# A change to a kernel

A Trainium2 kernel in raw Bass. Each change is traced through the code before it is run; then its result is given, and at the end why.

## The inputs

The reference program's inputs, by name, type and shape:

~~~text
x: float32 [2, 256, 256]
ctx_1024: float32 [2, 4096, 256]
mask_1x1xSxS2_bk1: bool [1, 1, 256, 4096]
L0_xattn_w_q: float32 [256, 256]
L0_xattn_b_q: float32 [256]
L0_xattn_w_k: float32 [256, 256]
L0_xattn_b_k: float32 [256]
L0_xattn_w_v: float32 [256, 256]
L0_xattn_b_v: float32 [256]
L0_xattn_w_o: float32 [256, 256]
L0_xattn_b_o: float32 [256]
L0_attn_Wq: float32 [256, 256]
L0_attn_Wk: float32 [256, 256]
L0_attn_Wv: float32 [512, 256]
L0_attn_Wg: float32 [512, 256]
L0_attn_Wo: float32 [256, 512]
L0_attn_gnorm_w: float32 [128]
L0_ffn_gate_w: float32 [256, 8]
L0_ffn_gate_b: float32 [8]
L0_ffn_expert_w: float32 [8, 256, 256]
L0_ffn_expert_b: float32 [8, 256]
~~~

## The kernel

This version passes the check below. Parts that the changes do not touch are left out, as marked.

~~~python
from contextlib import ExitStack, contextmanager
import numpy as np
import concourse.bass as bass
from concourse import mybir
F32 = mybir.dt.float32
BF16 = mybir.dt.bfloat16
I32 = mybir.dt.int32
U8 = mybir.dt.uint8
U16 = mybir.dt.uint16
ALU = mybir.AluOpType
ACT = mybir.ActivationFunctionType
AXX = mybir.AxisListType.X
P = 128
NB = 2
NQ = 256
D = 256
NKEY = 4096
NH, DK = 16, 16
QT = NQ // P
TT = NB * QT
KIN = D // P
CH = 512
NCH = NKEY // CH
KT = CH // P
G = 4
NG = NH // G
STAGES = NB * NG
PADV = 32
K_PART = (0, 1, 2, 0, 1, 0)
K_RUNS = ((0, 3), (3, 2), (5, 1))
Q_PART = (0, 0, 0, 1, 1, 2)
NPROD = len(K_PART)
MROW = NPROD * DK
KROWS = MROW + 3
HF = P // DK
HIDDEN = -1e30
MAX_FLOOR = -1e20
RH, RDK, RDV = 4, 64, 128
NV = RH * RDV
NE = 8
EPS = 1e-5
RSQRT_MAGIC = float(0x5F3759DF)
NEWTON = 3
AHEAD = 2
TILES = QT * G
A_PER = STAGES * TILES
A_FIRST = AHEAD * TILES
U_PER = STAGES * KT
X_PER = 2 * STAGES
MAX_OPS = 5
FIRST_PIECES = (("k", 0, 0), ("k", 0, 1), ("k", 1, 0), ("k", 1, 1), ("v", 0, 0), ("v", 0, 1))
PIECES = {(0, 0): ("v", 1, 0), (0, 2): ("v", 1, 1), (2, 0): ("k", 0, 0), (2, 2): ("k", 0, 1),
          (4, 1): ("v", 0, 0), (4, 3): ("v", 0, 1), (5, 1): ("k", 1, 0), (5, 3): ("k", 1, 1)}
PIECE_AT = {where: n for n, where in enumerate(PIECES)}
KV_FIRST, KV_PER = 6, 8
KE_FIRST, KE_PER = 8, 8
VE_FIRST, VE_PER = 2, 4
# ... lines 58 to 72 left out
RING = {more: ring(more) for more in (True, False)}
def turned(t):
    return max(2 * t - 1, 0)
def out_turned(st, more):
    return min(2 * st + 2, X_PER - 1) if more or st < STAGES - 2 else 2 * STAGES - 3 + st - (STAGES - 2)
DVE_PER = STAGES * (MAX_OPS + 1) + 1
CREDIT = 3
TURNS = [("at", 0), ("at", 1), ("at", 2), ("at", 3), ("n2", 0), ("n2", 1), ("qk", 0), ("n2", 2), ("qk", 1),
         ("n2", 3), ("qk", 2), ("qk", 3), ("y", 0), ("y", 1), ("n3", 0), ("n3", 1), ("w", 0),
         ("y", 2), ("y", 3), ("w", 1), ("n3", 2), ("n3", 3), ("w", 2), ("w", 3)]
SIDES = [("ro", 0), ("ro", 1), ("logit", 0), ("logit", 1), ("bias", 0), ("ro", 2), ("ro", 3), ("bias", 1),
         ("logit", 2), ("logit", 3), ("bias", 2), ("bias", 3)]
TURN_AT = {use: n for n, use in enumerate(TURNS)}
SIDE_AT = {use: n for n, use in enumerate(SIDES)}
TB, SIDE = 0, 2
TWO_BANKS = 6
def turn_bank(kind, t):
    n = TURN_AT[kind, t]
    return n % 2 if n < TWO_BANKS else TB
PAIR_BANKS = (5, 6, 1, 7)
RET_BANKS = (1, 7, 3, 4)
def build(nc, a):
    with ExitStack() as ctx:
        def sb(name, shape, dt=F32):
            return ctx.enter_context(nc.sbuf_tensor(name, shape, dt))
        def sem(name):
            return ctx.enter_context(nc.semaphore(name))
        ident = sb("ident", [P, P])
        identb = sb("identb", [P, P], BF16)
        ones = sb("ones", [P, 1])
# ... lines 103 to 125 left out
        mask_all = sb("mask_all", [P, QT, NKEY], U8)
# ... lines 127 to 129 left out
        hid_end = sb("hid_end", [P, QT, NCH])
        seen = sb("seen", [P, QT, NCH])
        hidden = sb("hidden", [P, QT, NCH])
# ... lines 133 to 149 left out
        vals = sb("vals", [P, NB, KT, NH, PADV])
        prob = sb("prob", [P, 3, G * NQ])
        junk = sb("junk", [P, 2, CH], BF16)
        outT = sb("outT", [P, 2, NQ])
# ... lines 154 to 193 left out
        bank = ctx.enter_context(nc.psum_tensor("bank", [P, 8, 512], F32))
        A0, S0, OB, XB = 0, 2, 6, 7
# ... lines 196 to 211 left out
        K_READS = 16 * len(K_RUNS)
        evacuated = {"max": (s["max_read"], A_PER), "k": (s["k_evac"], KE_PER), "v": (s["v_evac"], VE_PER)}
        kscr, qscr, mscr = a["kscr"], a["qscr"], a["mscr"]
        block = ctx.enter_context(nc.Block())
        def settle(eng):
            eng.sem_inc(s["settled"], 1)
        @contextmanager
        def each_chunk(eng, count):
            with eng.Fori(0, 2) as fours:
                with eng.If(fours * 4 < count):
                    with eng.Fori(0, 2) as twos:
                        with eng.If(fours * 4 + twos * 2 < count):
                            with eng.Fori(0, 2) as ones_:
                                with eng.If(fours * 4 + twos * 2 + ones_ < count):
                                    yield fours * 4 + twos * 2 + ones_
        @block.sync
        def _(sp):
            for t in range(QT):
                sp.dma_start(mask_all[:, t, :], a["mask"][t * P:(t + 1) * P, :]).then_inc(mask_loaded[t], 16)
            sp.dma_start(index[:, :], a["index"]).then_inc(s["index_loaded"], 16)
            def load_ctx(c, b):
                sp.dma_start(ctxT[:, b, :, :], a["ctxT"][b, :, bass.ds(c * CH, CH)].rearrange("(f p) k -> p f k", p=P)
                             ).then_inc(ctx_loaded[b], 16)
            def load_masks(c):
                sp.dma_start(mask_q[:, :, :], a["mask"][:, bass.ds(c * CH, CH)].rearrange("(t p) k -> p t k", p=P)
                             ).then_inc(s["masks_loaded"], 16)
                sp.dma_start(mask_k[:, :, :], a["maskT"][bass.ds(c * CH, CH), :].rearrange("(t p) q -> p t q", p=P)
                             ).then_inc(s["masks_loaded"], 16)
            def write_k(b):
                sp.dma_start(kscr[b].rearrange("f c r k -> r (f c) k"), kpart[:, b, :, :, :].rearrange("p f c k -> p (f c) k")
                             ).then_inc(s["k_written"], 16)
            def read_k(b):
                for i, parts in K_RUNS:
                    sp.dma_start(kstack[DK * i:DK * (i + parts), b, :, :].rearrange("r (f h) k -> r f (h k)", f=KIN),
                                 kscr[b, :, 0:parts].rearrange("f c (d h) k -> (c d) f (h k)", h=HF)).then_inc(k_stacked[b], 16)
            def turn_maximum(nth, st, before):
                b, g = divmod(st, NG)
                if before is not None:
                    sp.wait_ge(s["mrows_loaded"], before)
                    settle(sp)
                sp.wait_ge(s["mrows_ready"], nth)
                sp.dma_start(mscr[st], mrows[:, st % 2, :]).then_inc(s["mrows_written"], 16)
                sp.wait_ge(s["mrows_written"], nth * 16)
                sp.dma_start(qstack[MROW:KROWS, G * g:G * g + G, b, :],
                             mscr[st].rearrange("(c h) q -> c h q", c=3)).then_inc(s["mrows_loaded"], 16)
# ... lines 257 to 279 left out
            for f in range(KIN):
                sp.wait_ge(half_stacked[f], 16 * (len(K_RUNS) + NPROD))
            sp.sem_inc(k_stacked[0], K_READS)
            sp.sem_inc(s["k_written"], 16)
            sp.wait_ge(s["k_cut"], 1)
            write_k(1)
            turn_maximum(1, 0, None)
            for w, nm in ((w_reto, "w_reto"), (w_gate, "w_gate")):
                sp.dma_start(w[:, :, :], a[nm].rearrange("(c p) n -> p c n", p=P)).then_inc(s["late_loaded"], 16)
# ... lines 289 to 294 left out
            def chunk(it, more):
                if more:
                    nxt = sp.value_load(chunk_list[0:1, bass.ds(it + 1, 1)], min_val=0, max_val=NCH - 1)
                for t in range(STAGES):
                    if t < STAGES - 1:
                        turn_maximum(it * STAGES + t + 2, t + 1, (it * STAGES + t + 1) * 16)
                    if t == 0:
                        sp.wait_ge(s["k_written"], it * 32 + 32)
                        settle(sp)
                        sp.wait_ge(s["score_ready"], it * U_PER + 1)
                        read_k(1)
                        if more:
                            sp.wait_ge(ctx_loaded[0], it * 16 + 16)
                            load_ctx(nxt, 0)
                    if t == 3 and more:
                        sp.wait_ge(s["k_cut"], it * 2 + 2)
                        settle(sp)
                        sp.wait_ge(k_stacked[0], (it + 1) * K_READS)
                        write_k(0)
                    if t == 4 and more:
                        sp.wait_ge(s["k_written"], it * 32 + 48)
                        settle(sp)
                        sp.wait_ge(s["score_ready"], it * U_PER + U_PER // NB + 1)
                        read_k(0)
                    if t == 6 and more:
                        sp.wait_ge(s["k_cut"], it * 2 + 3)
                        settle(sp)
                        sp.wait_ge(k_stacked[1], (it + 1) * K_READS)
                        write_k(1)
                    if t == 1 and more:
                        sp.wait_ge(s["kv_ready"], it * KV_PER + KV_FIRST + 2)
                        settle(sp)
                        sp.wait_ge(ctx_loaded[1], it * 16 + 16)
                        load_ctx(nxt, 1)
                        sp.wait_ge(s["hideq_ready"], it + 1)
                        settle(sp)
                        sp.wait_ge(s["hidek_ready"], it * KT + KT)
                        settle(sp)
                        sp.wait_ge(s["masks_loaded"], it * 32 + 32)
                        load_masks(nxt)
                if more:
                    turn_maximum(it * STAGES + STAGES + 1, 0, (it + 1) * STAGES * 16)
                    sp.wait_ge(s["k_written"], it * 32 + 64)
                    settle(sp)
                    sp.wait_ge(s["mrows_loaded"], (it + 1) * STAGES * 16 + 16)
                    settle(sp)
# ... lines 341 to 348 left out
        def _(pool):
            constants = ((ones[:, :], 1.0), (vals[:, :, :, :, :], 0.0), (vals[:, :, :, :, DK:DK + 1], 1.0),
                         (kstack[MROW:KROWS, :, :, :], 1.0), (mrun[:, :, :], MAX_FLOOR), (acc[:, :, :, :], 0.0))
            for i, (where, value) in enumerate(constants):
                if i:
                    pool.wait_ge(s["const_ready"], i)
                pool.memset(where, value).then_inc(s["const_ready"], 1)
            pool.wait_ge(s["const_ready"], len(constants))
            def split_k(b, nth):
                rest = pool.tensor_tensor(k_rest[:, :, :], k32[:, b, :, :], kpart[:, b, :, 0, :], ALU.subtract)
                rest.then_inc(s["pool_cut"], 1)
                pool.wait_ge(s["pool_cut"], nth * 2 - 1)
                pool.tensor_tensor(kpart[:, b, :, 1, :], k32[:, b, :, :], kpart[:, b, :, 0, :], ALU.subtract).then_inc(s["pool_cut"], 1)
                pool.wait_ge(s["pool_cut"], nth * 2)
                pool.tensor_tensor(kpart[:, b, :, 2, :], k_rest[:, :, :], kpart[:, b, :, 1, :], ALU.subtract).then_inc(s["k_cut"], 1)
            pool.wait_ge(s["k_evac"], 8)
            pool.wait_ge(s["k_half"], KIN)
            split_k(1, 1)
            pool.wait_ge(s["list_ready"], 2)
            more_chunks = pool.value_load(n_more[0:1, 0:1], min_val=0, max_val=NCH - 1)
            with each_chunk(pool, more_chunks) as it:
                for b in range(NB):
                    pool.wait_ge(s["k_evac"], it * KE_PER + KE_FIRST + 4 * (b + 1))
                    pool.wait_ge(s["k_cut"], it * NB + 1 + b)
                    settle(pool)
                    split_k(b, it * NB + b + 2)
                settle(pool)
        def first_bank(i):
            return A0 + i % 6
        @block.tensor
        def _(pe):
            pe.sem_inc(s["prob_used"], CREDIT)
            pe.sem_inc(s["score_ready"], 1)
            pe.wait_ge(s["const_ready"], 1)
            pe.wait_ge(s["seen_ready"], 1)
            for t in range(QT):
                mm = pe.matmul(bank[0:1, XB, 0:NCH], ones[:, :], seen[:, t, :], start=(t == 0), stop=(t == QT - 1))
            mm.then_inc(s["seen_summed"], 1)
            def project(kind, b, half, bk_):
                if kind == "k":
                    for c in range(KIN):
                        mm = pe.matmul(bank[:, bk_, :], wk[:, c, half * P:(half + 1) * P], ctxT[:, b, c, :],
                                       start=(c == 0), stop=(c == KIN - 1))
                else:
                    for kt in (2 * half, 2 * half + 1):
                        for c in range(KIN):
                            mm = pe.matmul(bank[:, bk_, (kt % 2) * D:(kt % 2 + 1) * D],
                                           ctxT[:, b, c, kt * P:(kt + 1) * P], wv[:, c, :],
                                           start=(c == 0), stop=(c == KIN - 1))
                mm.then_inc(s["kv_ready"], 1)
            def max_tile(st, i, bk_):
                b, g = divmod(st, NG)
                qt, j = divmod(i, G)
                pe.matmul(bank[:, bk_, :], qstack[0:MROW, G * g + j, b, qt * P:(qt + 1) * P],
                          kstack[0:MROW, b, G * g + j, :], start=True, stop=True).then_inc(s["max_ready"], 1)
            def turn_maximum(st):
                for qt in range(QT):
                    mm = pe.transpose(xbank_b[0:3 * G, qt * P:(qt + 1) * P],
                                      mpart[:, st % 2, qt, :, :].rearrange("p c h -> p (c h)"), identb[:, :])
                mm.then_inc(s["x_ready"], 1)
            pe.wait_ge(s["ident_ready"], 16 + 1)
            for t in range(TT):
                pe.wait_ge(s["xn_ready"], t + 1)
                for f in range(KIN):
                    mm = pe.transpose(bank[:, S0 + f, t * P:(t + 1) * P], xn[:, t, f * P:(f + 1) * P], ident[:, :])
            mm.then_inc(s["xnT_ready"], 1)
            pe.wait_ge(s["w_loaded"], 8 * 16)
            for n_, (kind, b, half) in enumerate(FIRST_PIECES):
                pe.wait_ge(ctx_loaded[b], 16)
                if n_ == 2:
                    pe.wait_ge(s["xnT_evac"], 2)
                    for f in range(KIN):
                        for c in range(KIN):
                            mm = pe.matmul(bank[:, S0 + 2 + f, :], wq[:, c, f * P:(f + 1) * P], xnT[:, c, :], start=(c == 0), stop=(c == KIN - 1))
                        mm.then_inc(s["q_ready"], 1)
                if n_ >= 2:
                    pe.wait_ge(s["k_evac"], 2 * (n_ - 1))
                project(kind, b, half, A0 + n_ % 2)
            pe.wait_ge(s["hidden_ready"], 1)
            for t in range(QT):
                mm = pe.matmul(bank[0:1, XB, 0:NCH], ones[:, :], hidden[:, t, :], start=(t == 0), stop=(t == QT - 1))
            mm.then_inc(s["hidden_summed"], 1)
            pe.wait_ge(half_stacked[0], 16 * (len(K_RUNS) + NPROD))
            for i in range(A_FIRST):
                if i < 2:
                    pe.wait_ge(s["v_evac"], i + 1)
                elif i < 6:
                    pe.wait_ge(s["q_evac"], 2 * KIN + 1)
                else:
                    pe.wait_ge(s["max_read"], i + 1 - 6)
                max_tile(i // TILES, i % TILES, first_bank(i))
                if i == TILES + 1:
                    pe.wait_ge(s["clear_ready"], 1)
                    pe.wait_ge(s["max_cut"], 1)
                    turn_maximum(0)
            pe.wait_ge(s["const_ready"], 6)
            pe.wait_ge(k_stacked[0], K_READS)
            more_chunks = pe.value_load(n_more[0:1, 0:1], min_val=0, max_val=NCH - 1)
            def score_pair(it, st, kt, jj, masked):
                b, g = divmod(st, NG)
                u = st * KT + kt
                if jj == 0:
                    pe.wait_ge(s["prob_ready"], it * U_PER + u - 1 + CREDIT)
                out = bank[:, S0 + 2 * (u % 2) + jj, :]
                for hh in range(2):
                    h = G * g + 2 * jj + hh
                    mm = pe.matmul(out[:, hh * NQ:(hh + 1) * NQ], kstack[0:KROWS, b, h, kt * P:(kt + 1) * P],
                                   qstack[0:KROWS, h, b, :], start=(hh == 0 or not masked), stop=not masked, skip_group_check=True)
                if masked:
                    mm = pe.matmul(out, identb[:, :], hide_k[:, kt, :].unsqueeze(1).to_broadcast([P, 2, NQ]),
                                   start=False, stop=True, skip_group_check=True)
                if jj == 1:
                    mm.then_inc(s["score_ready"], 1)
            def value_unit(it, u):
                st, kt = divmod(u, KT)
                b, g = divmod(st, NG)
                if kt == 0:
                    pe.wait_ge(s["outT_ready"], it * STAGES + st + 1)
                pe.wait_ge(s["prob_ready"], it * U_PER + u + 1 + CREDIT)
                for j in range(G):
                    mm = pe.matmul(bank[32 * j:32 * j + PADV, OB, 0:NQ], vals[:, b, kt, G * g + j, :],
                                   prob[:, u % 3, j * NQ:(j + 1) * NQ], start=(kt == 0), stop=(kt == KT - 1),
                                   tile_position=(0, 32 * j), skip_group_check=True)
                mm.then_inc(s["prob_used"], 1)
            def turn_outputs(it, st):
                pe.wait_ge(s["outT_ready"], it * STAGES + st + 2)
                for qt in range(QT):
                    mm = pe.transpose(bank[:, XB, qt * P:(qt + 1) * P], outT[:, st % 2, qt * P:(qt + 1) * P], ident[:, :])
                mm.then_inc(s["x_ready"], 1)
            def steps(it, more, masked):
                for t in range(STAGES):
                    for k in range(KT):
                        if t == 2 and k == 0:
                            pe.wait_ge(k_stacked[1], (it + 1) * K_READS)
                        ahead = more or t + AHEAD < STAGES
                        if t == 6 and k == 0 and more:
                            pe.wait_ge(k_stacked[0], (it + 2) * K_READS)
                        def next_tile(i):
                            bk_, kind, count = RING[more]["max", t, i]
                            sem_, per = evacuated[kind]
                            pe.wait_ge(sem_, it * per + count)
                            max_tile((t + AHEAD) % STAGES, i, A0 + bk_)
                        if ahead:
                            next_tile(2 * k)
# ... lines 493 to 515 left out
                        if k == 0 and (more or t + 1 < STAGES):
# ... lines 517 to 519 left out
                            else:
                                pe.wait_ge(s["combined"], it * STAGES + max(t - 1, 0) + 1)
                            turn_maximum((t + 1) % STAGES)
                        if k == 2 and t >= 1:
# ... lines 524 to 531 left out
            def chunk(it, more):
                no_hidden = pe.value_load(clear_list[0:1, bass.ds(it, 1)], min_val=0, max_val=1)
                with pe.If(no_hidden < 1):
                    steps(it, more, True)
                with pe.If(no_hidden > 0):
                    steps(it, more, False)
# ... lines 538 to 541 left out
            def turn(kind, t, out, src, blocks, width=P):
                assert TURNS[len(turns)] == (kind, t)
                before = len(turns) - 1 if len(turns) < TWO_BANKS else len(turns)
                if before > 0:
                    pe.wait_ge(s["turn_taken"], before)
                for f in range(blocks):
                    mm = pe.transpose(out[:, f * P:(f + 1) * P], src[:, f * width:(f + 1) * width], ident[:, :])
                mm.then_inc(s["turned"], 1)
                turns.append((kind, t))
            def taken(kind, t):
                pe.wait_ge(s["turn_taken"], TURN_AT[kind, t] + 1)
            def side(kind, t):
                assert SIDES[len(sides)] == (kind, t)
                if sides:
                    pe.wait_ge(s["side_taken"], len(sides))
                sides.append((kind, t))
                return bank[:, SIDE, :]
            def attention_out(t):
                taken("at", t)
                for c in range(KIN):
                    mm = pe.matmul(bank[:, 2 + t, 0:D], xnT[:, c, t * P:(t + 1) * P], wo[:, c, :], start=(c == 0), stop=(c == KIN - 1))
                mm.then_inc(s["o_ready"], 1)
            def turn_at(t):
                pe.wait_ge(s["at_ready"], t + 1)
                turn("at", t, bank[:, turn_bank("at", t), :], at_tok[:, t, :], KIN)
# ... lines 567 to 574 left out
            def turn_xn(kind, t):
                pe.wait_ge(s[kind + "_ready"], t + 1)
                turn(kind, t, bank[:, turn_bank(kind, t), :], xn[:, t, :], KIN)
            def project_ret(t, m):
                taken("n2", t)
                pe.wait_ge(s["x1_taken"], min(m + 1, TT))
                if t:
                    pe.wait_ge(s[("rope_read", "v_taken", "gated_ready")[m]], t)
                for c in range(KIN):
                    mm = pe.matmul(bank[:, 2 + m, :], xnT[:, c, t * P:(t + 1) * P], w_ret[:, c, m * 512:(m + 1) * 512],
                                   start=(c == 0), stop=(c == KIN - 1))
                mm.then_inc(s["proj_ready"], 1)
            def turn_qk(t):
                pe.wait_ge(s["rope_ready"], t + 1)
                turn("qk", t, bank[:, TB, :], qk_rot[:, t % 2, :], 4)
# ... lines 590 to 601 left out
            def ret_scores(r):
# ... lines 603 to 609 left out
                out = bank[:, 5 + r % 2, :]
                tk = b * NQ
                pe.matmul(out[:, 0:NQ], qkT[lo:lo + RDK, 2 + h // 2, tk:tk + P], qkT[lo:lo + RDK, h // 2, tk:tk + NQ],
                          start=True, stop=True)
                pe.matmul(out[:, NQ:NQ + P], qkT[lo:lo + RDK, 2 + h // 2, tk + P:tk + NQ],
                          qkT[lo:lo + RDK, h // 2, tk + P:tk + NQ], start=True, stop=True).then_inc(s["att_ready"], 1)
            def ret_values(r):
                b, h = divmod(r, RH)
# ... lines 618 to 637 left out
            def retention_out(t):
                taken("y", t)
                pe.wait_ge(s["rope_read"], TT)
                out = side("ro", t)
                for c in range(4):
                    mm = pe.matmul(out[:, 0:D], yT[:, c, t * P:(t + 1) * P], w_reto[:, c, :], start=(c == 0), stop=(c == 3))
                mm.then_inc(s["side_ready"], 1)
            def turn_y(t):
                pe.wait_ge(s["y_ready"], RH * (t + 1))
                turn("y", t, bank[:, TB, :], y_tok[:, t, :], 4)
            def logits(t):
                taken("n3", t)
                out = side("logit", t)
                for c in range(KIN):
                    mm = pe.matmul(out[:, 0:NE], xnT[:, c, t * P:(t + 1) * P], w_gate[:, c, :], start=(c == 0), stop=(c == KIN - 1))
                mm.then_inc(s["side_ready"], 1)
            def pair(t, pr):
                m = t * (NE // 2) + pr
                if m >= len(PAIR_BANKS):
                    pe.wait_ge(s["pair_read"], 2 * (m - len(PAIR_BANKS) + 1))
                for c in range(KIN):
                    mm = pe.matmul(bank[:, PAIR_BANKS[m % 4], :], xnT[:, c, t * P:(t + 1) * P],
                                   w_exp[:, c, 2 * pr:2 * pr + 2, :], start=(c == 0), stop=(c == KIN - 1))
                mm.then_inc(s["pair_ready"], 1)
            def turn_weights(t):
                pe.wait_ge(s["w_ready"], t // QT + 1)
                turn("w", t, bank[0:NE, TB, :], nwts[:, t, :], 1, NE)
            def biases(t):
                taken("w", t)
                out = side("bias", t)
                pe.matmul(out[:, 0:D], wT[:, t, :], b_exp[:, :], start=True, stop=True).then_inc(s["side_ready"], 1)
# ... lines 669 to 699 left out
            pair(1, 3)
            turn_xn("n3", 3)
            logits(2)
            pair(2, 0)
            logits(3)
            pair(2, 1)
            pair(2, 2)
            turn_weights(2)
            pair(2, 3)
            biases(2)
            turn_weights(3)
            pair(3, 0)
            biases(3)
            for pr in range(1, 4):
                pair(3, pr)
        @block.scalar
        def _(act):
            act.sem_inc(s["prob_ready"], CREDIT)
            act.sem_inc(s["outT_ready"], 1)
            for t in range(TT):
                act.dma_start(x_in[:, t, :], a["x"][t * P:(t + 1) * P, :]).then_inc(s["x_loaded"], 16)
            act.dma_start(ident[:, :], a["ident"]).then_inc(s["ident_ready"], 16)
            for w, nm in ((wk, "wk"), (wq, "wq"), (wv, "wv"), (wo, "wo")):
                act.dma_start(w[:, :, :], a[nm].rearrange("(c p) n -> p c n", p=P)).then_inc(s["w_loaded"], 16)
            for w, nm in ((bk, "bk"), (bq, "bq"), (bv, "bv")):
                act.dma_start(w[:, :], a[nm]).then_inc(s["w_loaded"], 16)
            act.dma_start(bo_row[:, :], a["bo"].rearrange("(a n) -> a n", a=1).to_broadcast([P, D])).then_inc(s["w_loaded"], 16)
            act.wait_ge(s["ident_ready"], 16)
            act.copy(identb[:, :], ident[:, :]).then_inc(s["ident_ready"], 1)
            act.wait_ge(s["w_loaded"], 8 * 16)
            act.mul(bq4[:, :], bq[:, :], DK ** -0.5).then_inc(s["q_evac"], 1)
            act.wait_ge(s["q_evac"], 1)
            def take(kind, b, half, bk_):
                if kind == "k":
                    act.activation(k32[:, b, half, :], bank[:, bk_, :], ACT.Identity, bias=bk[:, half:half + 1]).then_inc(s["k_evac"], 1)
                    act.activation(kpart[:, b, half, 0, :], bank[:, bk_, :], ACT.Identity, bias=bk[:, half:half + 1]).then_inc(s["k_evac"], 1)
                else:
                    act.copy(vals[:, b, 2 * half:2 * half + 2, :, 0:DK],
                             bank[:, bk_, :].rearrange("p (k h d) -> p k h d", k=2, h=NH)).then_inc(s["v_evac"], 1)
            act.wait_ge(s["xnT_ready"], 1)
            for f in range(KIN):
                act.copy(xnT[:, f, :], bank[:, S0 + f, :]).then_inc(s["xnT_evac"], 1)
            for n_, (kind, b, half) in enumerate(FIRST_PIECES):
                if n_ == 2:
                    for f in range(KIN):
                        act.wait_ge(s["q_ready"], f + 1)
                        act.activation(q32[:, f, :], bank[:, S0 + 2 + f, :], ACT.Identity, bias=bq4[:, f:f + 1], scale=DK ** -0.5).then_inc(s["q_evac"], 1)
                        act.activation(qpart[:, f, 0, :], bank[:, S0 + 2 + f, :], ACT.Identity, bias=bq4[:, f:f + 1], scale=DK ** -0.5).then_inc(s["q_evac"], 1)
                if n_ == 4:
                    act.wait_ge(s["const_ready"], 3)
                act.wait_ge(s["kv_ready"], n_ + 1)
                take(kind, b, half, A0 + n_ % 2)
            act.wait_ge(s["diff_ready"], 1)
            act.activation(alpha[:, 0, :], mdiff[:, 0, :], ACT.Exp).then_inc(s["alpha_ready"], 1)
            act.wait_ge(s["list_ready"], 2)
            more_chunks = act.value_load(n_more[0:1, 0:1], min_val=0, max_val=NCH - 1)
            def take_outputs(it, st):
                act.wait_ge(s["prob_used"], it * U_PER + (st + 1) * KT + CREDIT)
                act.copy(outT[:, st % 2, :], bank[:, OB, 0:NQ]).then_inc(s["outT_ready"], 1)
            def chunk(it, more):
                for t in range(STAGES):
                    for k in range(KT):
                        u = t * KT + k
                        act.wait_ge(s["score_ready"], it * U_PER + u + 2)
                        act.wait_ge(s["prob_used"], it * U_PER + u - 2 + CREDIT)
                        act.activation(prob[:, u % 3, :], bank[:, S0 + 2 * (u % 2):S0 + 2 * (u % 2) + 2, :].rearrange("p b n -> p (b n)"),
                                       ACT.Exp).then_inc(s["prob_ready"], 1)
                        if (t, k) in PIECES and (more or t == 0):
                            kind, b, half = PIECES[t, k]
                            act.wait_ge(s["kv_ready"], it * KV_PER + KV_FIRST + PIECE_AT[t, k] + 1)
                            take(kind, b, half, A0 + RING[more][kind, t, k][0])
                        if k == 0 and t >= 1:
                            take_outputs(it, t - 1)
                        if k == 1 and (more or t + 1 < STAGES):
                            st = (t + 1) % STAGES
                            act.wait_ge(s["diff_ready"], it * STAGES + t + 2)
                            act.activation(alpha[:, st % 4, :], mdiff[:, st % 2, :], ACT.Exp).then_inc(s["alpha_ready"], 1)
                take_outputs(it, STAGES - 1)
# ... lines 778 to 781 left out
            def take_turn(kind, t, out, src, **how):
                assert TURNS[len(takes)] == (kind, t)
                act.wait_ge(s["turned"], len(takes) + 1)
                act.activation(out, src, ACT.Identity if "bias" in how else ACT.Copy, **how).then_inc(s["turn_taken"], 1)
                takes.append((kind, t))
            def take_xn(kind, t):
                take_turn(kind, t, xnT[:, :, t * P:(t + 1) * P], bank[:, turn_bank(kind, t), 0:D].rearrange("p (f q) -> p f q", f=KIN))
# ... lines 789 to 792 left out
            def take_v(t):
                act.wait_ge(s["proj_ready"], 3 * t + 2)
                act.copy(v_tok[:, t, :], bank[:, 3, :]).then_inc(s["v_taken"], 1)
            def gate(t):
                act.wait_ge(s["proj_ready"], 3 * t + 3)
                if t >= 2:
                    act.wait_ge(s["gated_ready"], t - 1)
                act.activation(tanh_g[:, t % 2, :], bank[:, 4, :], ACT.Tanh, scale=0.5).then_inc(s["tanh_ready"], 1)
            def take_qk(t):
                take_turn("qk", t, qkT[:, :, t * P:(t + 1) * P], bank[:, TB, :].rearrange("p (f q) -> p f q", f=4))
            def squares_of(t):
                act.wait_ge(s["ret_ready"], RH * (t // QT + 1))
                if t >= 2:
                    act.wait_ge(s["sq_ready"], RH * (t - 1))
                for h in range(RH):
                    act.activation(squares[:, t % 2, h * RDV:(h + 1) * RDV], bank[:, RET_BANKS[t], h * RDV:(h + 1) * RDV],
                                   ACT.Square, accum_out=sumsq[:, t, h:h + 1]).then_inc(s["sq_ready"], 1)
            def take_y(t):
                take_turn("y", t, yT[:, :, t * P:(t + 1) * P], bank[:, TB, :].rearrange("p (f q) -> p f q", f=4), scale=gn[:, 0:1])
            def gate_exp(t):
                act.wait_ge(s["neg_max"], t // QT + 1)
                act.activation(gexp[:, t, :], glog[:, t, :], ACT.Exp, bias=gmax[:, t:t + 1], accum_out=gsum[:, t:t + 1]).then_inc(s["exp_ready"], 1)
            def take_weights(t):
                take_turn("w", t, wT[:, t, :], bank[0:NE, TB, 0:P])
# ... lines 817 to 851 left out
        def _(dve):
            count = {"dve_pre": 0, "dve_post": 0}
            def then(which, ins, wait=True):
                count[which] += 1
                ins.then_inc(s[which], 1)
                if wait:
                    dve.wait_ge(s[which], count[which])
            def rsqrt(which, arg, c1, c2, res, between=()):
                others = list(between)
                then(which, dve.tensor_scalar(res.bitcast(I32), arg.bitcast(I32), -0.5, RSQRT_MAGIC, ALU.mult, ALU.add))
                for _ in range(NEWTON):
                    then(which, dve.scalar_tensor_tensor(c1, res, -0.5, arg, ALU.mult, ALU.mult))
                    if others:
                        others.pop(0)()
                    then(which, dve.tensor_tensor(c2, c1, res, ALU.mult))
                    then(which, dve.scalar_tensor_tensor(res, c2, 1.5, res, ALU.add, ALU.mult))
                assert not others
            def layernorms(which, src, tiles, done, between=()):
                t0, m = tiles[0], len(tiles)
                for t in tiles:
                    then(which, dve.bn_stats(stats[:, t, :], src[:, t, :]), t == tiles[-1])
                for t in tiles:
                    then(which, dve.bn_aggr(moments[:, t, :], stats[:, t, :]), t == tiles[-1])
                then(which, dve.tensor_scalar(nw[:, 0, 0:m], moments[:, t0:t0 + m, 1], EPS, None, ALU.add))
                rsqrt(which, nw[:, 0, 0:m], nw[:, 1, 0:m], nw[:, 2, 0:m], nw[:, 3, 0:m], between)
                for t in tiles:
                    dve.tensor_scalar(xn[:, t, :], src[:, t, :], moments[:, t, 0:1], nw[:, 3, t - t0:t - t0 + 1],
                                      ALU.subtract, ALU.mult).then_inc(s[done], 1)
                dve.wait_ge(s[done], tiles[-1] + 1)
            dve.sem_inc(s["combined"], 1)
            then("dve_pre", dve.memset(tiny[:, :, :], 0.0), False)
            for t in range(QT):
                dve.wait_ge(mask_loaded[t], 16)
                then("dve_pre", dve.tensor_reduce(hid_end[:, t, :], mask_all[:, t, :].bitcast(U16).rearrange("p (c k) -> p c k", c=NCH), AXX, ALU.min), t == QT - 1)
            dve.wait_ge(s["index_loaded"], 16)
            dve.tensor_scalar(seen[:, :, :], hid_end[:, :, :], 256.5, None, ALU.is_lt).then_inc(s["seen_ready"], 1)
            dve.wait_ge(s["seen_summed"], 1)
            flag = tiny[:, 1, NCH:2 * NCH]
            then("dve_pre", dve.tensor_scalar(flag, bank[0:1, XB, 0:NCH], 0.5, None, ALU.is_gt))
            for i, sh in enumerate((1, 2, 4)):
                then("dve_pre", dve.tensor_tensor(tiny[:, 2 + i, NCH:2 * NCH], tiny[:, 1 + i, NCH:2 * NCH],
# ... lines 893 to 896 left out
            for r in range(NCH):
                then("dve_pre", dve.scalar_tensor_tensor(rank_eq[:, r, :], rank, float(r + 1), numbered, ALU.is_equal, ALU.mult), r == NCH - 1)
            then("dve_pre", dve.tensor_reduce(tiny[:, 6, 0:NCH], rank_eq[:, :, :], AXX, ALU.add))
            dve.tensor_copy(chunk_list[:, :], tiny[:, 6, 0:NCH + 1]).then_inc(s["list_ready"], 1)
            dve.tensor_scalar(n_more[:, :], rank[:, NCH - 1:NCH], 1.0, 1.0, ALU.max, ALU.subtract).then_inc(s["list_ready"], 1)
            dve.wait_ge(s["x_loaded"], 16 * TT)
            layernorms("dve_pre", x_in, range(TT), "xn_ready")
            def take_maximum(st, i, bk_):
                dve.tensor_tensor_reduce(junk[:, i % 2, :], bank[:, bk_, :], hide_q[:, i // G, :],
                                         1.0, -3e38, ALU.add, ALU.max, cmax[:, st % 2, i:i + 1]).then_inc(s["max_read"], 1)
            def new_maximum(st, nth, link):
                mp, mv = mpart[:, st % 2, :, :, :], mnew[:, :].rearrange("p (t h) -> p t h", t=QT)
                link(dve.tensor_tensor(mnew[:, :], mrun[:, st, :], cmax[:, st % 2, :], ALU.max))
                dve.tensor_tensor(mdiff[:, st % 2, :], mrun[:, st, :], mnew[:, :], ALU.subtract).then_inc(s["diff_ready"], 1)
                link(dve.tensor_scalar(mp[:, :, 0, :], mv, -1.0, None, ALU.mult))
                dve.wait_ge(s["diff_ready"], nth)
                link(dve.tensor_copy(mrun[:, st, :], mnew[:, :]), wait=False)
                link(dve.scalar_tensor_tensor(mrest[:, :, :], mv, -1.0, mp[:, :, 0, :], ALU.mult, ALU.subtract), wait=False)
                link(dve.scalar_tensor_tensor(mp[:, :, 1, :], mv, -1.0, mp[:, :, 0, :], ALU.mult, ALU.subtract))
                dve.tensor_tensor(mp[:, :, 2, :], mrest[:, :, :], mp[:, :, 1, :], ALU.subtract).then_inc(s["max_cut"], 1)
            def pre(ins, wait=True):
                then("dve_pre", ins, wait)
            def cut_half(rest, whole, parts, done):
                pre(dve.tensor_tensor(rest, whole, parts(0), ALU.subtract))
                pre(dve.tensor_copy(parts(1), rest))
                dve.tensor_tensor(parts(2), rest, parts(1), ALU.subtract).then_inc(done, 1)
            dve.wait_ge(s["masks_loaded"], 32)
            dve.tensor_scalar(hide_q[:, :, :], mask_q[:, :, :], HIDDEN, None, ALU.mult).then_inc(s["hideq_ready"], 1)
            for f in range(KIN):
                dve.wait_ge(s["k_evac"], 2 * f + 2)
                cut_half(k_rest[:, f, :], k32[:, 0, f, :], lambda c: kpart[:, 0, f, c, :], s["k_half"])
            for f in range(KIN):
                dve.wait_ge(s["q_evac"], 2 * f + 3)
                cut_half(q_rest[:, f, :], q32[:, f, :], lambda c: qpart[:, f, c, :], s["q_cut"])
            for kt in range(KT):
                dve.tensor_scalar(hide_k[:, kt, :], mask_k[:, kt, :], HIDDEN, None, ALU.mult).then_inc(s["hidek_ready"], 1)
            for t in range(QT):
                pre(dve.tensor_reduce(hid_end[:, t, :], mask_all[:, t, :].bitcast(U16).rearrange("p (c k) -> p c k", c=NCH), AXX, ALU.max), t == QT - 1)
            dve.tensor_scalar(hidden[:, :, :], hid_end[:, :, :], 0.5, None, ALU.is_gt).then_inc(s["hidden_ready"], 1)
            dve.wait_ge(s["hidden_summed"], 1)
            pre(dve.tensor_scalar(clear[:, 0, :], bank[0:1, XB, 0:NCH], 0.5, None, ALU.is_lt))
            pre(dve.tensor_tensor(clear[:, 1, :], clear[:, 0, :], flag, ALU.mult))
            for r in range(NCH):
                pre(dve.scalar_tensor_tensor(rank_eq[:, r, :], rank, float(r + 1), clear[:, 1, :], ALU.is_equal, ALU.mult), r == NCH - 1)
            pre(dve.tensor_reduce(clear[:, 0, :], rank_eq[:, :, :], AXX, ALU.add))
            dve.tensor_copy(clear_list[:, :], clear[:, 0, :]).then_inc(s["clear_ready"], 1)
            dve.wait_ge(s["w_loaded"], 8 * 16)
            pre(dve.tensor_tensor(xbo[:, :, :], x_in[:, :, :], bo_row[:, :].unsqueeze(1).to_broadcast([P, TT, D]), ALU.add))
            dve.wait_ge(s["const_ready"], 6)
            dve.wait_ge(s["hideq_ready"], 1)
            for i in range(A_FIRST):
                dve.wait_ge(s["max_ready"], i + 1)
                if i >= 2:
                    dve.wait_ge(s["max_read"], i - 1)
                take_maximum(i // TILES, i % TILES, first_bank(i))
                if i % TILES == TILES - 1:
                    dve.wait_ge(s["max_read"], i + 1)
                    new_maximum(i // TILES, i // TILES + 1, pre)
                if i == TILES + 1:
                    dve.wait_ge(s["x_ready"], 1)
                    dve.tensor_copy(mrows[:, 0, :], xbank_b[0:3 * G, 0:NQ]).then_inc(s["mrows_ready"], 1)
            dve.wait_ge(s["list_ready"], 2)
            more_chunks = dve.value_load(n_more[0:1, 0:1], min_val=0, max_val=NCH - 1)
            def chunk(it, more):
                done = [0]
                def link(ins, wait=True):
                    done[0] += 1
                    ins.then_inc(s["dve_loop"], 1)
                    if wait:
                        dve.wait_ge(s["dve_loop"], it * DVE_PER + done[0])
                def combine(st):
                    dve.wait_ge(s["alpha_ready"], it * STAGES + st + 1)
                    link(dve.tensor_tensor(acc[:, st, :, :], acc[:, st, :, :],
                                           alpha[:, st % 4, :].unsqueeze(2).to_broadcast([P, QT * G, DK + 1]), ALU.mult))
                    dve.wait_ge(s["x_ready"], it * X_PER + 1 + out_turned(st, more) + 1)
                    dve.tensor_tensor(acc[:, st, :, :], acc[:, st, :, :],
                                      bank[:, XB, 0:NQ].rearrange("p (i e) -> p i e", e=PADV)[:, :, 0:DK + 1], ALU.add).then_inc(s["combined"], 1)
                    dve.wait_ge(s["combined"], it * STAGES + st + 2)
                def hide_next(kt):
                    dve.wait_ge(s["score_ready"], it * U_PER + (STAGES - 1) * KT + kt + 2)
                    settle(dve)
                    dve.tensor_scalar(hide_k[:, kt, :], mask_k[:, kt, :], HIDDEN, None, ALU.mult).then_inc(s["hidek_ready"], 1)
                for t in range(STAGES):
                    ahead = more or t + AHEAD < STAGES
                    for k in range(KT):
                        if k == 1 and (more or t + 1 < STAGES):
                            dve.wait_ge(s["x_ready"], it * X_PER + 1 + turned(t) + 1)
                            dve.wait_ge(s["mrows_written"], (it * STAGES + t + 1) * 16)
                            dve.tensor_copy(mrows[:, (t + 1) % 2, :], xbank_b[0:3 * G, 0:NQ]).then_inc(s["mrows_ready"], 1)
                        for i in (2 * k, 2 * k + 1) if ahead else ():
                            n_ = A_FIRST + t * TILES + i
                            dve.wait_ge(s["max_ready"], it * A_PER + n_ + 1)
                            dve.wait_ge(s["max_read"], it * A_PER + n_ - 1)
                            settle(dve)
                            take_maximum((t + AHEAD) % STAGES, i, A0 + RING[more]["max", t, i][0])
                        if t == STAGES - 1 and k >= 1 and more:
                            hide_next(k - 1)
                        if k == 2 and t >= 1:
                            combine(t - 1)
                    if ahead:
                        dve.wait_ge(s["max_read"], it * A_PER + A_FIRST + (t + 1) * TILES)
                        dve.wait_ge(s["alpha_ready"], it * STAGES + t + 1)
                        new_maximum((t + AHEAD) % STAGES, it * STAGES + t + AHEAD + 1, link)
                    if t == STAGES - AHEAD - 1 and more:
                        dve.wait_ge(s["masks_loaded"], (it + 2) * 32)
                        link(dve.tensor_scalar(hide_q[:, :, :], mask_q[:, :, :], HIDDEN, None, ALU.mult))
                        dve.sem_inc(s["hideq_ready"], 1)
                if more:
                    hide_next(KT - 1)
                combine(STAGES - 1)
                settle(dve)
                assert done[0] == DVE_PER or not more, done[0]
# ... lines 1009 to 1011 left out
            def post(ins, wait=True):
                then("dve_post", ins, wait)
# ... lines 1014 to 1027 left out
            HP = 2 * RH
            def rope_products(t):
                dve.wait_ge(s["proj_ready"], 3 * t + 1)
                qk = bank[:, 2, :].rearrange("p (h e) -> p h e", e=RDK // 2)
                co, si = (rope[:, i, t % 2, :].unsqueeze(1).to_broadcast([P, 2 * HP, RDK // 2]) for i in (0, 1))
                xc, xs = (ropes[:, i, :].rearrange("p (h e) -> p h e", e=RDK // 2) for i in (0, 1))
                post(dve.tensor_tensor(xc, qk, co, ALU.mult))
                dve.tensor_tensor(xs, qk, si, ALU.mult).then_inc(s["rope_read"], 1)
                dve.wait_ge(s["rope_read"], t + 1)
            c4, s4 = (ropes[:, i, :].rearrange("p (h two e) -> p h two e", two=2, e=RDK // 2) for i in (0, 1))
            def rotated(t):
                return qk_rot[:, t % 2, :].rearrange("p (h two e) -> p h two e", two=2, e=RDK // 2)
            def rope_first(t):
                if t >= 2:
                    dve.wait_ge(s["turned"], TURN_AT["qk", t - 2] + 1)
                post(dve.tensor_tensor(rotated(t)[:, :, 0, :], c4[:, :, 0, :], s4[:, :, 1, :], ALU.subtract), False)
            def rope_second(t):
                dve.tensor_tensor(rotated(t)[:, :, 1, :], c4[:, :, 1, :], s4[:, :, 0, :], ALU.add).then_inc(s["rope_ready"], 1)
            def gate_product(t):
                dve.wait_ge(s["tanh_ready"], t + 1)
                dve.scalar_tensor_tensor(gated[:, t, :], tanh_g[:, t % 2, :], 1.0, bank[:, 4, :], ALU.add, ALU.mult).then_inc(s["gated_ready"], 1)
# ... lines 1049 to 1054 left out
            def decay_weights(r):
                dve.wait_ge(s["att_ready"], r + 1)
                if r >= 2:
                    dve.wait_ge(s["ret_ready"], r - 1)
                dve.tensor_tensor(attn[:, r % 2, :], bank[:, 5 + r % 2, 0:3 * P], decay[:, r % RH, :], ALU.mult).then_inc(s["att_done"], 1)
# ... lines 1060 to 1072 left out
            def second_stream(b, between=()):
                tiles = range(QT * b, QT * b + QT)
                for t in tiles:
                    n_ = SIDE_AT["ro", t] + 1
                    dve.wait_ge(s["side_ready"], n_)
                    dve.tensor_tensor(x2[:, t, :], bank[:, SIDE, 0:D], x1[:, t, :], ALU.add).then_inc(s["side_taken"], 1)
                dve.wait_ge(s["side_taken"], n_)
                dve.wait_ge(s["y_ready"], RH * QT * (b + 1))
                layernorms("dve_post", x2, tiles, "n3_ready", between)
            def gate_logits(b):
                tiles = range(QT * b, QT * b + QT)
                both = slice(QT * b, QT * b + QT)
                for t in tiles:
                    n_ = SIDE_AT["logit", t] + 1
                    dve.wait_ge(s["side_ready"], n_)
                    dve.tensor_tensor(glog[:, t, :], bank[:, SIDE, 0:NE], gb_row[:, :], ALU.add).then_inc(s["side_taken"], 1)
                dve.wait_ge(s["side_taken"], n_)
                dve.tensor_reduce(gmax[:, both], glog[:, both, :], AXX, ALU.max, negate=True).then_inc(s["neg_max"], 1)
            def gate_weights(b):
                both = slice(QT * b, QT * b + QT)
                def wide(i):
                    return gw1[:, i, :].unsqueeze(2).to_broadcast([P, QT, NE])
# ... lines 1095 to 1097 left out
                post(dve.scalar_tensor_tensor(gexp[:, both, :], glog[:, both, :], 0.1, glog[:, both, :], ALU.is_ge, ALU.mult))
                post(dve.tensor_reduce(gw1[:, 1, :], gexp[:, both, :], AXX, ALU.add))
                post(dve.scalar_tensor_tensor(gw1[:, 2, :], gw1[:, 1, :], 0.0, gw1[:, 1, :], ALU.is_equal, ALU.add))
                post(dve.reciprocal(gw1[:, 3, :], gw1[:, 2, :]))
                dve.tensor_tensor(nwts[:, both, :], gexp[:, both, :], wide(3), ALU.mult).then_inc(s["w_ready"], 1)
                dve.wait_ge(s["w_ready"], b + 1)
            def add_experts(t, experts):
                for e in experts:
                    m = t * (NE // 2) + e // 2
                    dve.wait_ge(s["pair_ready"], m + 1)
                    src = bank[:, PAIR_BANKS[m % 4], (e % 2) * D:(e % 2 + 1) * D]
                    dve.scalar_tensor_tensor(x_in[:, t, :], src, nwts[:, t, e:e + 1], x_in[:, t, :], ALU.mult, ALU.add).then_inc(s["pair_read"], 1)
                    dve.wait_ge(s["pair_read"], t * NE + e + 1)
            def add_biases(t):
                n_ = SIDE_AT["bias", t] + 1
                dve.wait_ge(s["side_ready"], n_)
                dve.tensor_tensor(x_in[:, t, :], x2[:, t, :], bank[:, SIDE, 0:D], ALU.add).then_inc(s["side_taken"], 1)
                dve.wait_ge(s["side_taken"], n_)
# ... lines 1116 to 1122 left out
            decay_weights(RH + 1)
            second_stream(0, [lambda: None, lambda: decay_weights(RH + 2)])
            decay_weights(RH + 3)
            gate_logits(0)
# ... lines 1127 to 1131 left out
            add_experts(0, [NE - 1])
            dve.sem_inc(s["out_done"], 1)
            add_biases(1)
            add_experts(1, range(0, 6))
            gate_logits(1)
            add_experts(1, range(6, NE))
            dve.sem_inc(s["out_done"], 1)
            gate_weights(1)
            for t in (2, 3):
                add_biases(t)
                add_experts(t, range(NE))
                dve.sem_inc(s["out_done"], 1)
def _shape_constants():
    half = RDK // 2
    inv = 1.0 / 10000.0 ** (np.arange(0, RDK, 2, dtype=np.float32) / np.float32(RDK))
    ang = (np.arange(NQ, dtype=np.float32)[:, None] * inv[None, :].astype(np.float32)).astype(np.float32)
    rope = np.stack([np.cos(ang), np.sin(ang)]).astype(np.float32)
    rope = np.ascontiguousarray(rope.reshape(2, QT, P, half).transpose(2, 0, 1, 3))
    gamma = 1.0 - 2.0 ** (-5.0 - np.arange(RH))
    j = np.arange(P)[:, None, None]
    i = np.concatenate([np.arange(NQ), np.arange(P)])[None, None, :]
    diff = i - j
    decay = np.where(diff >= 0, gamma[None, :, None] ** np.maximum(diff, 0), 0.0) * RDK ** -0.5
    return {"ident": np.eye(P, dtype=np.float32), "index": np.arange(NCH, dtype=np.float32)[None, :],
            "rope": rope, "decay": decay.astype(np.float32)}
def by_head(w):
    return w.reshape(KIN, HF, DK, *w.shape[1:]).swapaxes(1, 2).reshape(w.shape)
def kernel(**inputs):
# ... lines 1160 to 1178 left out
    args = {k: nc.dram_tensor(f"in_{k}", v.shape, mybir.dt.from_np(v.dtype), kind="ExternalInput").ap() for k, v in arrays.items()}
    args["kscr"] = nc.dram_tensor("kscr", (NB, KIN, 3, P, CH), BF16, kind="Internal").ap()
    args["qscr"] = nc.dram_tensor("qscr", (KIN, 3, P, TT * P), BF16, kind="Internal").ap()
    args["mscr"] = nc.dram_tensor("mscr", (STAGES, 3 * G, NQ), BF16, kind="Internal").ap()
    args["out"] = nc.dram_tensor("out_x", (NB * NQ, D), F32, kind="ExternalOutput").ap()
# ... lines 1184 to 1187 left out
~~~

## The check

Each version is built for the chip and then run in the instruction-level simulator with its race detector on. The run must end, and the outputs must be finite and agree with the reference within bounds. A version can fail by a data race, a semaphore race, a deadlock, NaN or inf, wrong values, a read of memory that it has not written, or a refusal by the build. The simulator fills memory that was never written with NaN and refuses most reads of bytes that still belong to an earlier tile. The race detector takes semaphore waits and drains, with what follows from them, as order. Queue order serves between TensorE's matmuls and transposes, except in the row-tile case below; on another engine it does not order a compute instruction's write after an earlier compute instruction's read, whatever the distance. It also counts as data races, when nothing orders them, two engines on one PSUM bank and 32-partition quadrant, reads included; two matmuls from different row tiles of one tiling mode into one bank and quadrant; and two Pool instructions in which different Q7 cores both read or both write the same 16 partitions, the cores being counted from each operand's start partition. A wait on an engine's compute instruction covers its earlier compute instructions. Most reads of SBUF or PSUM bytes last written under another tensor's name are refused, padding included.

## Change 1, to the kernel above

~~~diff
--- before.py
+++ after.py
@@ -416,6 +416,10 @@
             for n_, (kind, b, half) in enumerate(FIRST_PIECES):
                 pe.wait_ge(ctx_loaded[b], 16)
                 if n_ == 2:
+                    pe.wait_ge(s["hidden_ready"], 1)
+                    for t in range(QT):
+                        mm = pe.matmul(bank[0:1, XB, 0:NCH], ones[:, :], hidden[:, t, :], start=(t == 0), stop=(t == QT - 1))
+                    mm.then_inc(s["hidden_summed"], 1)
                     pe.wait_ge(s["xnT_evac"], 2)
                     for f in range(KIN):
                         for c in range(KIN):
@@ -424,10 +428,6 @@
                 if n_ >= 2:
                     pe.wait_ge(s["k_evac"], 2 * (n_ - 1))
                 project(kind, b, half, A0 + n_ % 2)
-            pe.wait_ge(s["hidden_ready"], 1)
-            for t in range(QT):
-                mm = pe.matmul(bank[0:1, XB, 0:NCH], ones[:, :], hidden[:, t, :], start=(t == 0), stop=(t == QT - 1))
-            mm.then_inc(s["hidden_summed"], 1)
             pe.wait_ge(half_stacked[0], 16 * (len(K_RUNS) + NPROD))
             for i in range(A_FIRST):
                 if i < 2:
@@ -466,12 +466,12 @@
                     pe.wait_ge(s["outT_ready"], it * STAGES + st + 1)
                 pe.wait_ge(s["prob_ready"], it * U_PER + u + 1 + CREDIT)
                 for j in range(G):
-                    mm = pe.matmul(bank[32 * j:32 * j + PADV, OB, 0:NQ], vals[:, b, kt, G * g + j, :],
+                    mm = pe.matmul(bank[32 * j:32 * j + PADV, OB, (st % 2) * NQ:(st % 2 + 1) * NQ], vals[:, b, kt, G * g + j, :],
                                    prob[:, u % 3, j * NQ:(j + 1) * NQ], start=(kt == 0), stop=(kt == KT - 1),
                                    tile_position=(0, 32 * j), skip_group_check=True)
                 mm.then_inc(s["prob_used"], 1)
             def turn_outputs(it, st):
-                pe.wait_ge(s["outT_ready"], it * STAGES + st + 2)
+                pe.wait_ge(s["outT_ready"], it * STAGES + st + 3)
                 for qt in range(QT):
                     mm = pe.transpose(bank[:, XB, qt * P:(qt + 1) * P], outT[:, st % 2, qt * P:(qt + 1) * P], ident[:, :])
                 mm.then_inc(s["x_ready"], 1)
@@ -715,7 +715,7 @@
         @block.scalar
         def _(act):
             act.sem_inc(s["prob_ready"], CREDIT)
-            act.sem_inc(s["outT_ready"], 1)
+            act.sem_inc(s["outT_ready"], 2)
             for t in range(TT):
                 act.dma_start(x_in[:, t, :], a["x"][t * P:(t + 1) * P, :]).then_inc(s["x_loaded"], 16)
             act.dma_start(ident[:, :], a["ident"]).then_inc(s["ident_ready"], 16)
@@ -755,7 +755,7 @@
             more_chunks = act.value_load(n_more[0:1, 0:1], min_val=0, max_val=NCH - 1)
             def take_outputs(it, st):
                 act.wait_ge(s["prob_used"], it * U_PER + (st + 1) * KT + CREDIT)
-                act.copy(outT[:, st % 2, :], bank[:, OB, 0:NQ]).then_inc(s["outT_ready"], 1)
+                act.copy(outT[:, st % 2, :], bank[:, OB, (st % 2) * NQ:(st % 2 + 1) * NQ]).then_inc(s["outT_ready"], 1)
             def chunk(it, more):
                 for t in range(STAGES):
                     for k in range(KT):
@@ -920,6 +920,9 @@
                 pre(dve.tensor_tensor(rest, whole, parts(0), ALU.subtract))
                 pre(dve.tensor_copy(parts(1), rest))
                 dve.tensor_tensor(parts(2), rest, parts(1), ALU.subtract).then_inc(done, 1)
+            for t in range(QT):
+                pre(dve.tensor_reduce(hid_end[:, t, :], mask_all[:, t, :].bitcast(U16).rearrange("p (c k) -> p c k", c=NCH), AXX, ALU.max), t == QT - 1)
+            dve.tensor_scalar(hidden[:, :, :], hid_end[:, :, :], 0.5, None, ALU.is_gt).then_inc(s["hidden_ready"], 1)
             dve.wait_ge(s["masks_loaded"], 32)
             dve.tensor_scalar(hide_q[:, :, :], mask_q[:, :, :], HIDDEN, None, ALU.mult).then_inc(s["hideq_ready"], 1)
             for f in range(KIN):
@@ -930,9 +933,6 @@
                 cut_half(q_rest[:, f, :], q32[:, f, :], lambda c: qpart[:, f, c, :], s["q_cut"])
             for kt in range(KT):
                 dve.tensor_scalar(hide_k[:, kt, :], mask_k[:, kt, :], HIDDEN, None, ALU.mult).then_inc(s["hidek_ready"], 1)
-            for t in range(QT):
-                pre(dve.tensor_reduce(hid_end[:, t, :], mask_all[:, t, :].bitcast(U16).rearrange("p (c k) -> p c k", c=NCH), AXX, ALU.max), t == QT - 1)
-            dve.tensor_scalar(hidden[:, :, :], hid_end[:, :, :], 0.5, None, ALU.is_gt).then_inc(s["hidden_ready"], 1)
             dve.wait_ge(s["hidden_summed"], 1)
             pre(dve.tensor_scalar(clear[:, 0, :], bank[0:1, XB, 0:NCH], 0.5, None, ALU.is_lt))
             pre(dve.tensor_tensor(clear[:, 1, :], clear[:, 0, :], flag, ALU.mult))
~~~

### Trace

1. Hunks in order.
- PE preamble: the wait on `hidden_ready`, two matmuls into `bank[0:1, XB, 0:NCH]` and the `hidden_summed` increment move from after the `FIRST_PIECES` loop to its trip `n_ == 2`.
- `value_unit`: the output in bank `OB` (6) becomes columns `(st % 2) * NQ` onwards, instead of 0:256.
- `turn_outputs`: the wait on `outT_ready` goes from +2 to +3.
- ACT preamble: the opening `outT_ready` increment goes from 1 to 2.
- `take_outputs`: the copy reads the matching half of bank 6.
- DVE preamble: the two max reductions into `hid_end` and the `hidden` comparison move ahead of the `masks_loaded` wait. The old copies are removed.

2. Could the moved hidden sum deadlock? DVE reaches it after `layernorms("dve_pre", x_in, ...)`, having needed only `seen_summed` from PE, which PE issues at its start. PE arrives at `n_ == 2` after the transposes, which need `xn_ready` from the same layernorms. DVE's next dependency on later PE work is `k_evac` 2 and 4. Those come from pieces 0 and 1, issued before PE stops on `hidden_ready`. ACT at `n_ == 2` waits for `q_ready`, which follows on PE. No cycle appears in these lines.

3. Do the moved instructions keep their data order?
- `hid_end` was read by the `seen` comparison. DVE then waited on `seen_summed`, and PE had waited on `seen_ready`, so the rewrite follows that read.
- `mask_all` was covered by `mask_loaded[t]` before the min reductions.
- The second reduction's `pre` waits for `dve_pre`, so `hidden` reads finished maxima.
- In bank XB, DVE's `flag` read was waited on through `dve_pre` long before `hidden_ready` rises, so PE's rewrite is ordered after it.
- DVE's `clear` read still follows `dve.wait_ge(s["hidden_summed"], 1)`. The next printed XB use, `turn_maximum(0)`, waits on `clear_ready`.
- `clear_ready` still comes after the `hide_k` writes.

This hunk therefore keeps its order.

4. Shapes of the new output. Half 1 is columns 256:512 of a 512-column fp32 bank, so it stays inside bank 6. Partitions are 32j to 32j+31 with `tile_position=(0, 32 * j)`, all in row tile 0. ACT reads 128 partitions by 256 columns and writes the same `outT` shape. The operands remain legal.

5. Counts on `outT_ready`. It starts at 2, and copy (it, st) raises it to it*8 + st + 3. `turn_outputs(it, st)` waits for exactly that value, so the transpose reads a completed copy. `value_unit` at `kt == 0` still waits for it*8 + st + 1. For it=0:
- st=0 waits for 1 and st=1 waits for 2, both met by the opening increment.
- st=2 waits for 3, which is copy 0.
- st=7 waits for 8, which is copy 5.

For it=1, st=0 waits for 9, which is copy (0, 6). A new stage therefore waits for the copy two stages back, which protects the reused half. It no longer waits for the immediately preceding stage's copy.

6. Is the preceding copy, now in the other half of the same bank, ordered by something else? ACT at t=1, k=0 issues the exp of u=4, raising `prob_ready` to 8. Then comes `take_outputs(it, t - 1)`, which waits for `prob_used` 1*4+3 = 7, meaning value units 0 to 3, and copies `bank[:, OB, 0:256]`. On PE, `value_unit` for u=4 waits on `outT_ready` 2 (free) and on `prob_ready` 4+1+3 = 8. That is met by the exp of u=4, issued before the copy. A wait on that exp covers only what ACT did earlier. PE can therefore write `bank[0:128, 6, 256:512]` while ACT reads `bank[0:128, 6, 0:256]`.

7. Could the different columns make this safe? The Trainium skill's PSUM page says collisions go by bank and 32-partition quadrant, not address. A TensorE write against a ScalarE read in one bank and quadrant is an error even for disjoint columns. The four column tiles cover all four quadrants, and so does ACT's read. The check counts the same thing as a data race.

8. Could another PE wait before unit 4 close it? The call sites of `value_unit` lie in omitted parts of `steps`, so their lag is not shown. Candidates:
- `score_pair` for u waits on `prob_ready` u-1+3, the exp of u-2. Before score 6 this covers the exp of 4, still ahead of the copy. Only score 7, waiting for the exp of 5, would cover it.
- ACT's exp of u waits for value unit u-3, so value units trail by at most a few steps. A lag of one or two steps leaves unit 4 before score 7.
- `turn_outputs(0)` would cover the copy, and DVE's `combine(0)` sits at t=1, k=2. The block under `if k == 2 and t >= 1` stands at the end of the step, after the omitted middle.
- `next_tile` waits at t=1 concern `max_read`, `k_evac` or `v_evac`, and `PIECES` has no entry at t=1.

No printed wait orders copy 0 before unit 4. The printed line that named that dependency, `pe.wait_ge(s["outT_ready"], it * STAGES + st + 1)`, is now satisfied one copy sooner.

9. Middle and last trips. At t=4 the copy of stage 3 (half 1) follows the exp of 16. Unit 16 writes half 0 after that same exp, having waited only for copy 2. At the end of a chunk, `take_outputs(it, STAGES - 1)` waits for unit 31 and reads half 1. The next chunk's stage 0 waits in `value_unit` for copy 6 and for its own exp. That exp follows copy 7 on ACT, so its `prob_ready` wait covers copy 7 and the boundary is ordered. The exposure lies inside a chunk, at each stage change.

10. Are the other consequences sound? `outT[:, st % 2]` is overwritten by copy st after `prob_used` for stage st. PE issues those units after `turn_outputs(st - 2)` if that call sits at k=2 of the preceding stage; its line is omitted. The `start` of stage st clears the whole bank's bits per quadrant. Stage st-1's matmuls are all issued earlier on PE, so no partial sum is lost. Only bits are cleared, so the other half's data survives. Nothing here gives wrong values ahead of the conflict.

11. Weighing. The preamble moves look sound, and the `outT_ready` counts agree with the two halves. The split buffer shares one PSUM bank between PE's writes and ACT's read, with the separating wait loosened. The forecast is a PSUM bank conflict on bank 6, first at stage 1's opening value unit against the copy of stage 0. The remaining doubt is the unseen placement of `value_unit`.

Verdict before the run: it fails with a data race (chance of passing: 4 in 100).

### Result

The version failed with a data race.

~~~text
PsumBankConflict: PSUM bank conflict (core 0): PE WRITE(bank) and the earlier Activation READ(bank) both use PSUM bank 6, partitions 0-31, and nothing orders them: the earlier instruction is Activation instruction #41 and engine PE is only synchronized with Activation instructions through #40.
Prior Instruction I-4497 : ACT TensorCopy wait:S[prob_used]>=R[Activation_tmp_4494] out=[dt.float32@outT_set:[[512, 128], [1, 256]]] in=[dt.float32@bank_set+3072:[[4096, 128], [1, 256]]]  update:S[outT_ready]++1
Current Instruction I-893 :  PE Matmult wait:S[prob_ready]>=R[PE_tmp_890] out=[dt.float32@bank_set+3328:[[4096, 32], [1, 256]]] in=[dt.float32@prob_set+1024:[[3072, 128], [1, 256]], dt.float32@vals_set+128:[[4096, 128], [1, 32]]] start_tensor_calc=True stop_tensor_calc=False tile_size=(128, 32) tile_position=(0, 0) 
~~~

## Why change 1 failed

Another version passed the same check. Against the failing version:

~~~diff
--- before.py
+++ after.py
@@ -466,12 +466,12 @@
                     pe.wait_ge(s["outT_ready"], it * STAGES + st + 1)
                 pe.wait_ge(s["prob_ready"], it * U_PER + u + 1 + CREDIT)
                 for j in range(G):
-                    mm = pe.matmul(bank[32 * j:32 * j + PADV, OB, (st % 2) * NQ:(st % 2 + 1) * NQ], vals[:, b, kt, G * g + j, :],
+                    mm = pe.matmul(bank[32 * j:32 * j + PADV, OB, 0:NQ], vals[:, b, kt, G * g + j, :],
                                    prob[:, u % 3, j * NQ:(j + 1) * NQ], start=(kt == 0), stop=(kt == KT - 1),
                                    tile_position=(0, 32 * j), skip_group_check=True)
                 mm.then_inc(s["prob_used"], 1)
             def turn_outputs(it, st):
-                pe.wait_ge(s["outT_ready"], it * STAGES + st + 3)
+                pe.wait_ge(s["outT_ready"], it * STAGES + st + 2)
                 for qt in range(QT):
                     mm = pe.transpose(bank[:, XB, qt * P:(qt + 1) * P], outT[:, st % 2, qt * P:(qt + 1) * P], ident[:, :])
                 mm.then_inc(s["x_ready"], 1)
@@ -715,7 +715,7 @@
         @block.scalar
         def _(act):
             act.sem_inc(s["prob_ready"], CREDIT)
-            act.sem_inc(s["outT_ready"], 2)
+            act.sem_inc(s["outT_ready"], 1)
             for t in range(TT):
                 act.dma_start(x_in[:, t, :], a["x"][t * P:(t + 1) * P, :]).then_inc(s["x_loaded"], 16)
             act.dma_start(ident[:, :], a["ident"]).then_inc(s["ident_ready"], 16)
@@ -755,7 +755,7 @@
             more_chunks = act.value_load(n_more[0:1, 0:1], min_val=0, max_val=NCH - 1)
             def take_outputs(it, st):
                 act.wait_ge(s["prob_used"], it * U_PER + (st + 1) * KT + CREDIT)
-                act.copy(outT[:, st % 2, :], bank[:, OB, (st % 2) * NQ:(st % 2 + 1) * NQ]).then_inc(s["outT_ready"], 1)
+                act.copy(outT[:, st % 2, :], bank[:, OB, 0:NQ]).then_inc(s["outT_ready"], 1)
             def chunk(it, more):
                 for t in range(STAGES):
                     for k in range(KT):
~~~

The rule comes from the check, the message and the Trainium skill's PSUM page: PSUM accesses by two engines must be ordered per bank and 32-partition quadrant, whatever the columns. The message's offsets are 3072 = 6·512, half 0 of bank 6, for ACT's read, and 3328 = 3072 + 256, half 1, for PE's write. `prob_set+1024` is slot 1 and `vals_set+128` is head 4, so the write is u = 4, st = 1, kt = 0.

With `act.sem_inc(s["outT_ready"], 2)`, that unit's wait for 1 + 1 = 2 is met before any copy. Its other wait, `prob_ready` 4 + 1 + 3 = 8, is met by the exp of u = 4. ACT issues that exp just before `take_outputs(it, 0)`, likely #40 against the copy's #41. Nothing then orders the copy before the write.

In the passing kernel the opening increment of 1 makes the same wait need copy 0. The repair restores it, with `turn_outputs` at +2 and both accesses on `0:NQ`. This is a cure: PE's write waits for the copy to complete.

A chip would be harmed where the two overlap: the skill's page on PSUM measured TensorE writes against ScalarE reads raising `PSUM_COLLISION`, disjoint columns included, with wrong data read.

The trace in hindsight. Step 6 decided it, with step 7 supplying the bank rule: exp of u = 4 brings `prob_ready` to 8, the copy comes after it, and unit 4's `outT_ready` wait for 2 is free. The message confirms that very pair. Step 8 rested on omitted `steps` lines for the lag of `value_unit` and the place of `turn_outputs`; the result settles that no unseen wait ordered copy 0 before unit 4. Steps 2 and 3 judged the preamble moves sound, and the passing version keeps them. Step 10's `outT` reuse also rested on an omitted call site; in the failing version it stays not run past the first conflict.

To carry over. When a PSUM buffer is double-buffered by halves of one bank and a semaphore credit is raised to match, check whether the loosened wait was the only order between one engine's write and another's read of that bank and quadrant. Disjoint columns do not separate them.
